# A change to a kernel

A Trainium2 kernel in raw Bass. Each change is traced through the code before it is run; then its result is given, and at the end why.

## The inputs

From the reference program:

~~~python
kernel_name = 'mk_xattn_ffn_d1_seqx_r8_7afb2b'
~~~

The reference program's inputs, by name, type and shape:

~~~text
x: float32 [4, 512, 128]
ctx_1024: float32 [4, 77, 128]
L0_xattn_Wq: float32 [128, 128]
L0_xattn_bq: float32 [128]
L0_xattn_Wk: float32 [128, 128]
L0_xattn_bk: float32 [128]
L0_xattn_Wv: float32 [128, 128]
L0_xattn_bv: float32 [128]
L0_ffn_w1: float32 [8, 512, 128]
L0_ffn_w2: float32 [8, 128, 256]
L0_ffn_router_w: float32 [8, 128]
~~~

## The kernel

This version passes the check below.

~~~python
import concourse.bass as bass
from concourse import mybir
from contextlib import ExitStack
def xattn_moe_kernel(
    nc: bass.Bass,
    x_rows: bass.AP,
    x_cols: bass.AP,
    key_pack: bass.AP,
    proj_pack: bass.AP,
    bv_row: bass.AP,
    w1_cols: bass.AP,
    w2_cols: bass.AP,
    out: bass.AP,
):
    fp32 = mybir.dt.float32
    fp32r = mybir.dt.float32r
    ALU = mybir.AluOpType
    ACT = mybir.ActivationFunctionType
    AX = mybir.AxisListType
    P = 128
    D = 128
    E = w2_cols.shape[1] // (2 * D)
    T = 512
    B = x_cols.shape[1] // T
    J = T // P
    KEYS = (key_pack.shape[1] - D - 2) // B
    S = 2 * E
    EPS = 1e-5
    FAR = 1e30
    BANKS = 2
    SIL = 4
    NY = 16
    NS = 4
    SPLIT_LAG = 10
    OUT_LAG = 12
    CPART = 4
    EP = E // CPART
    ctx = ExitStack()
    with ctx:
        def sb(name, shape, dt=fp32):
            return ctx.enter_context(nc.sbuf_tensor(name, shape, dt))
        def sem(name):
            return ctx.enter_context(nc.semaphore(name))
        x = sb("x", [P, B * J, D])
        xT = sb("xT", [D, B, T])
        kpack = sb("kpack", [D, B * KEYS + D + 2])
        ppack = sb("ppack", [D, 2 * D + E])
        bv = sb("bv", [KEYS, D])
        ctxT = kpack[:, 0:B * KEYS]
        wkT = kpack[:, B * KEYS:B * KEYS + D]
        bk = kpack[:, B * KEYS + D:B * KEYS + D + 1]
        bq = kpack[:, B * KEYS + D + 1:B * KEYS + D + 2]
        wq = ppack[:, 0:D]
        wvT = ppack[:, D:2 * D]
        wrT = ppack[:, 2 * D:2 * D + E]
        ident = sb("ident", [P, P])
        ones = sb("ones", [P, P])
        half_neg = sb("half_neg", [P, J])
        order = sb("order", [P, J, E])
        act_warm = sb("act_warm", [P, 1])
        wq_mean = sb("wq_mean", [D, 1])
        wq_scaled = sb("wq_scaled", [D, D])
        wq_c = sb("wq_c", [D, D])
        bq_rep = sb("bq_rep", [D, P])
        kT = sb("kT", [D, B * KEYS])
        mT = sb("mT", [D, B * KEYS])
        cbias = sb("cbias", [P, B * KEYS])
        v = sb("v", [KEYS, B, D])
        st = sb("st", [P, B * J, 6])
        mv = sb("mv", [P, B * J, 2])
        veps = sb("veps", [P, B * J])
        rstd = sb("rstd", [P, B * J])
        attn = sb("attn", [P, B * J, KEYS])
        nmax = sb("nmax", [P, B * J])
        esum = sb("esum", [P, B * J])
        rsum = sb("rsum", [P, B * J])
        eT = sb("eT", [KEYS, T])
        x2 = sb("x2", [P, J, D])
        st2 = sb("st2", [P, J, 6])
        mv2 = sb("mv2", [P, J, 2])
        veps2 = sb("veps2", [P, J])
        rstd2 = sb("rstd2", [P, J])
        xn2 = sb("xn2", [P, J, D])
        x2T = sb("x2T", [D, B, T])
        xh = sb("xh", [D, 2, T], fp32r)
        xl = sb("xl", [D, 2, T], fp32r)
        wr = sb("wr", [D, 2, E], fp32r)
        w1_hi = sb("w1_hi", [D, E, 4 * P], fp32r)
        w1_lo = sb("w1_lo", [D, E, 4 * P], fp32r)
        w2_hi = sb("w2_hi", [P, E, 2 * D], fp32r)
        w2_lo = sb("w2_lo", [P, E, 2 * D], fp32r)
        w2_raw = sb("w2_raw", [P, E, 2 * D])
        gates = sb("gates", [P, E, T])
        w1_raw = gates[:]
        top = sb("top", [P, J])
        top2 = sb("top2", [P, J])
        first1 = sb("first1", [P, J])
        first2 = sb("first2", [P, J])
        logits = sb("logits", [P, J, E])
        dist = sb("dist", [P, J, E])
        rest = sb("rest", [P, J, E])
        rest0 = sb("rest0", [P, J, E])
        mark1 = sb("mark1", [P, J, E])
        mark2 = sb("mark2", [P, J, E])
        pick1 = sb("pick1", [P, J, E])
        pick2 = sb("pick2", [P, J, E])
        picks = sb("picks", [P, J, E])
        tanh_h = sb("tanh_h", [P, J, E])
        den = sb("den", [P, J, E])
        rden = sb("rden", [P, J, E])
        prob = sb("prob", [P, J, E])
        psum_e = sb("psum_e", [P, J])
        rpsum = sb("rpsum", [P, J])
        probn = sb("probn", [P, J, E])
        comb = sb("comb", [P, E, J])
        combT = sb("combT", [E * J, P])
        silu = sb("silu", [P, SIL, T])
        y = sb("y", [P, NY, T])
        y_hi = sb("y_hi", [P, NS, T], fp32r)
        y_lo = sb("y_lo", [P, NS, T], fp32r)
        out_sb = sb("out_sb", [D, 2, T])
        comb_dram = nc.dram_tensor("comb_scratch", (B, E * J, P), fp32).ap()
        bank = [ctx.enter_context(nc.psum_tensor(f"bank{i}", [P, T], fp32)) for i in range(8)]
        gate_ps = bank[0:2]
        up_ps = bank[2:4]
        out_ps = bank[4]
        bank_e, bank_o, bank_r = bank[5], bank[6], bank[7]
        kT_ps, v_ps, m_ps, cb_ps = bank[0], bank[1], bank[2], bank[3]
        scores_ps = [bank_e, out_ps, bank[1], bank[3]]
        def parts(b):
            return [range(0, J // 2), range(J // 2, J)] if b == 0 else [range(J)]
        def attn_bank(b, j):
            return bank_r if b == 0 and j >= J // 2 else bank_e
        def value_bank(b, j):
            return bank[1] if b == 0 and j >= J // 2 else bank_o
        s_kpack, s_ppack, s_bv = sem("s_kpack"), sem("s_ppack"), sem("s_bv")
        s_rows = [sem(f"s_rows{b}") for b in range(B)]
        s_cols = [sem(f"s_cols{b}") for b in range(B)]
        s_w1 = [sem(f"s_w1_{e}") for e in range(E)]
        s_w2 = [sem(f"s_w2_{e}") for e in range(2)]
        s_ident0, s_ident, s_ones, s_half, s_order = (
            sem("s_ident0"), sem("s_ident"), sem("s_ones"), sem("s_half"), sem("s_order"))
        s_wqmean, s_wqc, s_bqrep = sem("s_wqmean"), sem("s_wqc"), sem("s_bqrep")
        s_kT_ps, s_kT = sem("s_kT_ps"), sem("s_kT")
        s_v_ps, s_v = sem("s_v_ps"), sem("s_v")
        s_m_ps, s_mT = sem("s_m_ps"), sem("s_mT")
        s_cb_ps, s_cbias = sem("s_cb_ps"), sem("s_cbias")
        s_wrhi, s_wrlo = sem("s_wrhi"), sem("s_wrlo")
        s_w1hi, s_w1lo, s_w2hi, s_w2lo = sem("s_w1hi"), sem("s_w1lo"), sem("s_w2hi"), sem("s_w2lo")
        s_st, s_mv, s_veps, s_rstd = sem("s_st"), sem("s_mv"), sem("s_veps"), sem("s_rstd")
        s_score_ps, s_score, s_nmax, s_exp, s_rsum = (
            sem("s_score_ps"), sem("s_score"), sem("s_nmax"), sem("s_exp"), sem("s_rsum"))
        s_eT_ps, s_eT, s_av = sem("s_eT_ps"), sem("s_eT"), sem("s_av")
        s_x2, s_st2, s_mv2, s_veps2, s_rstd2, s_xn2 = (
            sem("s_x2"), sem("s_st2"), sem("s_mv2"), sem("s_veps2"), sem("s_rstd2"), sem("s_xn2"))
        s_x2T_ps, s_x2T, s_xnT_ps, s_xh, s_xl = (
            sem("s_x2T_ps"), sem("s_x2T"), sem("s_xnT_ps"), sem("s_xh"), sem("s_xl"))
        s_logit_ps, s_logits, s_top, s_dist, s_tanh = sem("s_logit_ps"), sem("s_logits"), sem("s_top"), sem("s_dist"), sem("s_tanh")
        s_mark1, s_first1, s_pick1, s_rest0, s_top2, s_rest, s_mark2, s_first2, s_pick2, s_picks = (
            sem("s_mark1"), sem("s_first1"), sem("s_pick1"), sem("s_rest0"), sem("s_top2"), sem("s_rest"),
            sem("s_mark2"), sem("s_first2"), sem("s_pick2"), sem("s_picks"))
        s_den, s_rden, s_prob, s_psum, s_rpsum, s_probn = (
            sem("s_den"), sem("s_rden"), sem("s_prob"), sem("s_psum"), sem("s_rpsum"), sem("s_probn"))
        s_comb, s_combT_ps, s_combT, s_comb_out = (
            sem("s_comb"), sem("s_combT_ps"), sem("s_combT"), sem("s_comb_out"))
        s_gates = [sem(f"s_gates{c}") for c in range(CPART)]
        s_gate, s_up, s_silu, s_y, s_yc, s_yh, s_yl, s_down = (
            sem("s_gate"), sem("s_up"), sem("s_silu"), sem("s_y"), sem("s_yc"), sem("s_yh"), sem("s_yl"),
            sem("s_down"))
        s_final, s_out = sem("s_final"), sem("s_out")
        block = ctx.enter_context(nc.Block())
        KEY_PARTS = [(0, KEYS), (KEYS, B * KEYS)]
        def bcast(ap, n):
            return ap.unsqueeze(2).to_broadcast([P, J, n])
        @block.sync
        def _(sp):
            sp.dma_start(kpack[:], key_pack).then_inc(s_kpack, 16)
            sp.dma_start(xT[:, 0, :], x_cols[:, 0:T]).then_inc(s_cols[0], 16)
            sp.dma_start(bv[:], bv_row.to_broadcast([KEYS, D])).then_inc(s_bv, 16)
            def load_w1(e):
                sp.dma_start(w1_raw[:, e, :], w1_cols[:, e * 4 * P:(e + 1) * 4 * P]).then_inc(s_w1[e], 16)
            def load_w2(part):
                half = E // 2
                sp.dma_start(w2_raw[:, part * half:(part + 1) * half, :],
                             w2_cols[:, part * half * 2 * D:(part + 1) * half * 2 * D]).then_inc(s_w2[part], 16)
            def store(b):
                sp.wait_ge(s_final, b + 1)
                sp.dma_start(out[:, b * T:(b + 1) * T], out_sb[:, b % 2, :]).then_inc(s_out, 16)
            def load_rows(b):
                sp.dma_start(x[:, b * J:(b + 1) * J, :],
                             x_rows[:, b * J * D:(b + 1) * J * D]).then_inc(s_rows[b], 16)
            def load_cols(b):
                sp.dma_start(xT[:, b, :], x_cols[:, b * T:(b + 1) * T]).then_inc(s_cols[b], 16)
            load_rows(1)
            load_w1(0)
            load_rows(2)
            load_rows(3)
            load_cols(1)
            load_w1(1)
            load_cols(2)
            load_cols(3)
            load_w2(0)
            for e in range(2, E):
                load_w1(e)
            load_w2(1)
            for b in range(B):
                sp.wait_ge(s_combT, b + 1)
                sp.dma_start(comb_dram[b, :, :], combT[:]).then_inc(s_comb_out, 16)
                sp.wait_ge(s_comb_out, 16 * (b + 1))
                if b >= 1:
                    sp.wait_ge(s_yc, S * b)
                else:
                    sp.wait_ge(s_w1lo, E)
                for c in range(CPART):
                    src = comb_dram[b, c * EP * J:(c + 1) * EP * J, :].rearrange("r p -> (r p)")
                    sp.dma_start(gates[:, c * EP:(c + 1) * EP, :].rearrange("p e t -> p (e t)"),
                                 src.unsqueeze(0).to_broadcast([P, EP * T])).then_inc(s_gates[c], 16)
                if b >= 1:
                    store(b - 1)
            store(B - 1)
            sp.wait_ge(s_out, 16 * B)
        @block.gpsimd
        def _(pool):
            nc.gpsimd.memset(ident[:], 0.0).then_inc(s_ident0, 1)
            nc.gpsimd.memset(half_neg[:], -0.5).then_inc(s_half, 1)
            pool.wait_ge(s_ident0, 1)
            nc.gpsimd.affine_select(out=ident[:], in_=ident[:], compare_op=ALU.not_equal, fill=1.0, base=0,
                                    pattern=[[-1, P]], channel_multiplier=1).then_inc(s_ident, 1)
            pool.wait_ge(s_half, 1)
            def inverse_std(variance, v_eps, r_std, s_mid, n_mid, s_done, n_done):
                nc.gpsimd.tensor_scalar(v_eps, variance, EPS, None, ALU.add).then_inc(s_mid, n_done)
                pool.wait_ge(s_mid, n_mid)
                nc.gpsimd.tensor_tensor(r_std, v_eps, half_neg[:, 0:n_done], ALU.pow).then_inc(s_done, n_done)
            def first_norm(b):
                r = slice(b * J, (b + 1) * J)
                pool.wait_ge(s_mv, J * (b + 1))
                inverse_std(mv[:, r, 1], veps[:, r], rstd[:, r], s_veps, J * (b + 1), s_rstd, J)
            def second_norm(b):
                if b >= 1:
                    pool.wait_ge(s_xn2, J * b)
                for part in parts(b):
                    r, done = slice(part.start, part.stop), J * b + part.stop
                    pool.wait_ge(s_mv2, done)
                    inverse_std(mv2[:, r, 1], veps2[:, r], rstd2[:, r], s_veps2, done, s_rstd2, len(part))
            def split_w1(e):
                pool.wait_ge(s_w1[e], 16)
                pool.wait_ge(s_w1hi, e + 1)
                nc.gpsimd.tensor_tensor(w1_lo[:, e, :], w1_raw[:, e, :], w1_hi[:, e, :].bitcast(fp32),
                                        ALU.subtract).then_inc(s_w1lo, 1)
            def split_w2(e):
                pool.wait_ge(s_w2[e // (E // 2)], 16)
                pool.wait_ge(s_w2hi, e + 1)
                nc.gpsimd.tensor_tensor(w2_lo[:, e, :], w2_raw[:, e, :], w2_hi[:, e, :].bitcast(fp32),
                                        ALU.subtract).then_inc(s_w2lo, 1)
            first_norm(0)
            first_norm(1)
            first_norm(2)
            first_norm(3)
            split_w1(0)
            second_norm(0)
            for e in range(1, E):
                split_w1(e)
                split_w2(e - 1)
            split_w2(E - 1)
            for b in range(B):
                if b + 1 < B:
                    second_norm(b + 1)
                for s in range(S):
                    g = S * b + s
                    if s % (S // CPART) == 0:
                        pool.wait_ge(s_gates[s // (S // CPART)], 16 * (b + 1))
                    pool.wait_ge(s_y, g + 1)
                    nc.gpsimd.tensor_tensor(y[:, g % NY, :], y[:, g % NY, :], gates[:, s // 2, :],
                                            ALU.mult).then_inc(s_yc, 1)
        @block.scalar
        def _(act):
            act.dma_start(ppack[:], proj_pack).then_inc(s_ppack, 16)
            act.dma_start(x[:, 0:J, :], x_rows[:, 0:J * D]).then_inc(s_rows[0], 16)
            act.wait_ge(s_ones, 1)
            nc.scalar.activation(act_warm[:], ones[:, 0:1], ACT.Exp)
            def move_k(i):
                a, z = KEY_PARTS[i]
                act.wait_ge(s_kT_ps, i + 1)
                nc.scalar.activation(kT[:, a:z], kT_ps[:, a:z], ACT.Identity, bias=bk).then_inc(s_kT, 1)
            def move_keys(i):
                a, z = KEY_PARTS[i]
                act.wait_ge(s_m_ps, i + 1)
                nc.scalar.activation(mT[:, a:z], m_ps[:, a:z], ACT.Copy).then_inc(s_mT, 1)
                act.wait_ge(s_cb_ps, i + 1)
                nc.scalar.activation(cbias[:, a:z], cb_ps[:, a:z], ACT.Copy).then_inc(s_cbias, 1)
            def softmax_exp(b):
                for j in range(b * J, (b + 1) * J):
                    act.wait_ge(s_nmax, j + 1)
                    nc.scalar.activation(attn[:, j, :], attn[:, j, :], ACT.Exp, bias=nmax[:, j:j + 1],
                                         accum_out=esum[:, j:j + 1]).then_inc(s_exp, 1)
            def weights_hi(e):
                act.wait_ge(s_w1[e], 16)
                nc.scalar.activation(w1_hi[:, e, :], w1_raw[:, e, :], ACT.Copy).then_inc(s_w1hi, 1)
                act.wait_ge(s_w2[e // (E // 2)], 16)
                nc.scalar.activation(w2_hi[:, e, :], w2_raw[:, e, :], ACT.Copy).then_inc(s_w2hi, 1)
            def move_eT(b):
                if b >= 1:
                    act.wait_ge(s_av, J * b)
                for part in parts(b):
                    t = slice(part.start * P, part.stop * P)
                    act.wait_ge(s_eT_ps, J * b + part.stop)
                    nc.scalar.activation(eT[:, t], attn_bank(b, part.start)[0:KEYS, t],
                                         ACT.Copy).then_inc(s_eT, len(part))
            def move_x2T(b):
                act.wait_ge(s_x2T_ps, b + 1)
                nc.scalar.activation(x2T[:, b, :], bank_o[:], ACT.Copy).then_inc(s_x2T, 1)
            def round_x(b):
                for part in parts(b):
                    t = slice(part.start * P, part.stop * P)
                    act.wait_ge(s_xnT_ps, J * b + part.stop)
                    nc.scalar.activation(xh[:, b % 2, t], attn_bank(b, part.start)[:, t],
                                         ACT.Copy).then_inc(s_xh, len(part))
            def router_tanh(b):
                act.wait_ge(s_dist, b + 1)
                if b >= 1:
                    act.wait_ge(s_prob, b)
                nc.scalar.activation(tanh_h[:], dist[:], ACT.Tanh, scale=0.5).then_inc(s_tanh, 1)
            def move_combT(b):
                act.wait_ge(s_combT_ps, b + 1)
                if b >= 1:
                    act.wait_ge(s_comb_out, 16 * b)
                nc.scalar.activation(combT[:], bank_r[0:E * J, 0:P], ACT.Copy).then_inc(s_combT, 1)
            def silu_step(g):
                act.wait_ge(s_gate, g + 1)
                if g >= SIL:
                    act.wait_ge(s_y, g - SIL + 1)
                nc.scalar.activation(silu[:, g % SIL, :], gate_ps[g % 2][:], ACT.Silu).then_inc(s_silu, 1)
            def round_y(g):
                act.wait_ge(s_yc, g + 1)
                if g >= NS:
                    act.wait_ge(s_down, g - NS + 1)
                nc.scalar.activation(y_hi[:, g % NS, :], y[:, g % NY, :], ACT.Copy).then_inc(s_yh, 1)
            move_k(0)
            move_keys(0)
            move_k(1)
            softmax_exp(0)
            move_eT(0)
            weights_hi(0)
            move_keys(1)
            move_x2T(0)
            weights_hi(1)
            round_x(0)
            for b in range(1, B):
                softmax_exp(b)
            router_tanh(0)
            for b in range(B):
                for s in range(S):
                    g = S * b + s
                    silu_step(g)
                    if b == 0 and s < E - 2:
                        weights_hi(s + 2)
                    if g >= SPLIT_LAG:
                        round_y(g - SPLIT_LAG)
                    if s == 4:
                        move_combT(b)
                    if b + 1 < B:
                        if s == 1:
                            move_eT(b + 1)
                        if s == 6:
                            move_x2T(b + 1)
                        if s == 9:
                            round_x(b + 1)
                        if s == 12:
                            router_tanh(b + 1)
            for g in range(S * B - SPLIT_LAG, S * B):
                round_y(g)
        @block.vector
        def _(dve):
            nc.vector.memset(ones[:], 1.0).then_inc(s_ones, 1)
            for e in range(E):
                last = nc.vector.memset(order[:, :, e], float(E - e))
            last.then_inc(s_order, 1)
            def first_stats(b):
                dve.wait_ge(s_rows[b], 16)
                for j in range(b * J, (b + 1) * J):
                    nc.vector.bn_stats(st[:, j, :], x[:, j, :]).then_inc(s_st, 1)
                for j in range(b * J, (b + 1) * J):
                    dve.wait_ge(s_st, j + 1)
                    nc.vector.bn_aggr(mv[:, j, :], st[:, j, :]).then_inc(s_mv, 1)
            def centre_wq():
                dve.wait_ge(s_ppack, 16)
                nc.vector.tensor_scalar(wq_scaled[:], wq, 1.0 / D, None, ALU.mult, ALU.add,
                                        accum_out=wq_mean[:]).then_inc(s_wqmean, 1)
                dve.wait_ge(s_kpack, 16)
                dve.wait_ge(s_ones, 1)
                nc.vector.tensor_scalar(bq_rep[:], ones[:], bq, None, ALU.mult).then_inc(s_bqrep, 1)
                dve.wait_ge(s_wqmean, 1)
                nc.vector.tensor_scalar(wq_c[:], wq, wq_mean[:], None, ALU.subtract).then_inc(s_wqc, 1)
            def split_router():
                nc.vector.tensor_copy(wr[:, 0, :], wrT).then_inc(s_wrhi, 1)
                dve.wait_ge(s_wrhi, 1)
                nc.vector.tensor_tensor(wr[:, 1, :], wrT, wr[:, 0, :].bitcast(fp32), ALU.subtract).then_inc(s_wrlo, 1)
            def move_v():
                dve.wait_ge(s_v_ps, 1)
                dve.wait_ge(s_bv, 16)
                nc.vector.tensor_tensor(v[:], v_ps[0:KEYS, :].rearrange("k (b d) -> k b d", d=D),
                                        bv[:].unsqueeze(1).to_broadcast([KEYS, B, D]), ALU.add).then_inc(s_v, 1)
            def scale_scores(b):
                dve.wait_ge(s_score_ps, b + 1)
                dve.wait_ge(s_rstd, J * (b + 1))
                dve.wait_ge(s_cbias, 1 if b == 0 else 2)
                for j in range(J):
                    n = b * J + j
                    nc.vector.scalar_tensor_tensor(
                        out=attn[:, n, :], in0=scores_ps[b][:, j * KEYS:(j + 1) * KEYS], scalar=rstd[:, n:n + 1],
                        in1=cbias[:, b * KEYS:(b + 1) * KEYS], op0=ALU.mult, op1=ALU.add).then_inc(s_score, 1)
                for part in parts(b):
                    r = slice(b * J + part.start, b * J + part.stop)
                    dve.wait_ge(s_score, r.stop)
                    nc.vector.tensor_reduce(nmax[:, r], attn[:, r, :], AX.X, ALU.max,
                                            negate=True).then_inc(s_nmax, len(part))
            def invert_sum(b):
                dve.wait_ge(s_exp, J * (b + 1))
                nc.vector.reciprocal(rsum[:, b * J:(b + 1) * J], esum[:, b * J:(b + 1) * J]).then_inc(s_rsum, 1)
            def attend(b, part):
                dve.wait_ge(s_av, J * b + part.stop)
                dve.wait_ge(s_rsum, b + 1)
                if b >= 1:
                    dve.wait_ge(s_x2T_ps, b)
                for j in part:
                    n = b * J + j
                    nc.vector.scalar_tensor_tensor(
                        out=x2[:, j, :], in0=value_bank(b, j)[:, j * D:(j + 1) * D], scalar=rsum[:, n:n + 1],
                        in1=x[:, n, :], op0=ALU.mult, op1=ALU.add).then_inc(s_x2, 1)
            def second_stats(b, part):
                if b >= 1:
                    dve.wait_ge(s_veps2, J * b)
                for j in part:
                    dve.wait_ge(s_x2, J * b + j + 1)
                    nc.vector.bn_stats(st2[:, j, :], x2[:, j, :]).then_inc(s_st2, 1)
                for j in part:
                    dve.wait_ge(s_st2, J * b + j + 1)
                    nc.vector.bn_aggr(mv2[:, j, :], st2[:, j, :]).then_inc(s_mv2, 1)
            def normalise(b, part):
                dve.wait_ge(s_rstd2, J * b + part.stop)
                if b >= 1:
                    dve.wait_ge(s_xnT_ps, J * b)
                for j in part:
                    nc.vector.tensor_scalar(xn2[:, j, :], x2[:, j, :], mv2[:, j, 0:1], rstd2[:, j:j + 1],
                                            ALU.subtract, ALU.mult).then_inc(s_xn2, 1)
            def split_x(b):
                for part in parts(b):
                    t = slice(part.start * P, part.stop * P)
                    dve.wait_ge(s_xh, J * b + part.stop)
                    nc.vector.tensor_tensor(xl[:, b % 2, t], attn_bank(b, part.start)[:, t],
                                            xh[:, b % 2, t].bitcast(fp32), ALU.subtract).then_inc(s_xl, len(part))
            logit_parts = bank_r[:, 0:J * 2 * E].rearrange("p (j h e) -> p j e h", h=2, e=E)
            def r_logits(b):
                dve.wait_ge(s_logit_ps, b + 1)
                nc.vector.tensor_reduce(logits[:], logit_parts, AX.X, ALU.add).then_inc(s_logits, 1)
            def r_top(b):
                dve.wait_ge(s_logits, b + 1)
                nc.vector.tensor_reduce(top[:], logits[:], AX.X, ALU.max).then_inc(s_top, 1)
            def r_dist(b):
                dve.wait_ge(s_top, b + 1)
                nc.vector.tensor_tensor(dist[:], logits[:], bcast(top[:], E), ALU.subtract).then_inc(s_dist, 1)
            def r_mark1(b):
                dve.wait_ge(s_dist, b + 1)
                nc.vector.scalar_tensor_tensor(out=mark1[:], in0=dist[:], scalar=0.0, in1=order[:],
                                               op0=ALU.is_equal, op1=ALU.mult).then_inc(s_mark1, 1)
            def r_first1(b):
                dve.wait_ge(s_mark1, b + 1)
                nc.vector.tensor_reduce(first1[:], mark1[:], AX.X, ALU.max).then_inc(s_first1, 1)
            def r_pick1(b):
                dve.wait_ge(s_first1, b + 1)
                nc.vector.tensor_tensor(pick1[:], mark1[:], bcast(first1[:], E), ALU.is_equal).then_inc(s_pick1, 1)
            def r_rest0(b):
                dve.wait_ge(s_pick1, b + 1)
                nc.vector.scalar_tensor_tensor(out=rest0[:], in0=pick1[:], scalar=-FAR, in1=dist[:],
                                               op0=ALU.mult, op1=ALU.add).then_inc(s_rest0, 1)
            def r_top2(b):
                dve.wait_ge(s_rest0, b + 1)
                nc.vector.tensor_reduce(top2[:], rest0[:], AX.X, ALU.max).then_inc(s_top2, 1)
            def r_rest(b):
                dve.wait_ge(s_top2, b + 1)
                nc.vector.tensor_tensor(rest[:], rest0[:], bcast(top2[:], E), ALU.is_equal).then_inc(s_rest, 1)
            def r_mark2(b):
                dve.wait_ge(s_rest, b + 1)
                nc.vector.tensor_tensor(mark2[:], rest[:], order[:], ALU.mult).then_inc(s_mark2, 1)
            def r_first2(b):
                dve.wait_ge(s_mark2, b + 1)
                nc.vector.tensor_reduce(first2[:], mark2[:], AX.X, ALU.max).then_inc(s_first2, 1)
            def r_pick2(b):
                dve.wait_ge(s_first2, b + 1)
                nc.vector.tensor_tensor(pick2[:], mark2[:], bcast(first2[:], E), ALU.is_equal).then_inc(s_pick2, 1)
            def r_picks(b):
                dve.wait_ge(s_pick2, b + 1)
                nc.vector.tensor_tensor(picks[:], pick1[:], pick2[:], ALU.add).then_inc(s_picks, 1)
            def r_den(b):
                dve.wait_ge(s_tanh, b + 1)
                nc.vector.tensor_scalar(den[:], tanh_h[:], -1.0, 1.0, ALU.mult, ALU.add).then_inc(s_den, 1)
            def r_rden(b):
                dve.wait_ge(s_den, b + 1)
                nc.vector.reciprocal(rden[:], den[:]).then_inc(s_rden, 1)
            def r_prob(b):
                dve.wait_ge(s_rden, b + 1)
                nc.vector.scalar_tensor_tensor(out=prob[:], in0=tanh_h[:], scalar=1.0, in1=rden[:],
                                               op0=ALU.add, op1=ALU.mult).then_inc(s_prob, 1)
            def r_psum(b):
                dve.wait_ge(s_prob, b + 1)
                nc.vector.tensor_reduce(psum_e[:], prob[:], AX.X, ALU.add).then_inc(s_psum, 1)
            def r_rpsum(b):
                dve.wait_ge(s_psum, b + 1)
                nc.vector.reciprocal(rpsum[:], psum_e[:]).then_inc(s_rpsum, 1)
            def r_probn(b):
                dve.wait_ge(s_rpsum, b + 1)
                nc.vector.tensor_tensor(probn[:], prob[:], bcast(rpsum[:], E), ALU.mult).then_inc(s_probn, 1)
            def r_comb(b):
                dve.wait_ge(s_picks, b + 1)
                dve.wait_ge(s_probn, b + 1)
                if b >= 1:
                    dve.wait_ge(s_combT_ps, b)
                nc.vector.tensor_tensor(comb[:].rearrange("p e j -> p j e"), picks[:], probn[:],
                                        ALU.mult).then_inc(s_comb, 1)
            def multiply(g):
                dve.wait_ge(s_up, g + 1)
                dve.wait_ge(s_silu, g + 1)
                if g >= NY:
                    dve.wait_ge(s_yl, g - NY + 1)
                nc.vector.tensor_tensor(y[:, g % NY, :], up_ps[g % 2][:], silu[:, g % SIL, :],
                                        ALU.mult).then_inc(s_y, 1)
            def split_y(g):
                dve.wait_ge(s_yh, g + 1)
                if g >= NS:
                    dve.wait_ge(s_down, g - NS + 1)
                nc.vector.tensor_tensor(y_lo[:, g % NS, :], y[:, g % NY, :], y_hi[:, g % NS, :].bitcast(fp32),
                                        ALU.subtract).then_inc(s_yl, 1)
            def finish(b):
                dve.wait_ge(s_down, S * (b + 1))
                dve.wait_ge(s_x2T, b + 1)
                if b >= 2:
                    dve.wait_ge(s_out, 16 * (b - 1))
                nc.vector.tensor_tensor(out_sb[:, b % 2, :], out_ps[:], x2T[:, b, :], ALU.add).then_inc(s_final, 1)
            def router_slot(b, slot):
                if slot == 0:
                    r_logits(b)
                    r_top(b)
                    r_dist(b)
                if slot == 1:
                    r_mark1(b)
                    r_first1(b)
                if slot == 2:
                    r_pick1(b)
                    r_den(b)
                    r_rest0(b)
                    r_rden(b)
                if slot == 3:
                    r_top2(b)
                    r_prob(b)
                    r_rest(b)
                    r_psum(b)
                if slot == 4:
                    r_mark2(b)
                    r_rpsum(b)
                    r_first2(b)
                    r_probn(b)
                if slot == 5:
                    r_pick2(b)
                    r_picks(b)
                if slot == 6:
                    r_comb(b)
            centre_wq()
            first_stats(0)
            first_stats(1)
            scale_scores(0)
            first_stats(2)
            move_v()
            first_stats(3)
            invert_sum(0)
            for part in parts(0):
                attend(0, part)
                second_stats(0, part)
            dve.wait_ge(s_order, 1)
            split_router()
            for part in parts(0):
                normalise(0, part)
            scale_scores(1)
            split_x(0)
            for b in range(2, B):
                scale_scores(b)
            for b in range(1, B):
                invert_sum(b)
            for slot in range(7):
                router_slot(0, slot)
            for b in range(B):
                for s in range(S):
                    g = S * b + s
                    multiply(g)
                    if b + 1 < B:
                        if s == 4:
                            second_stats(b + 1, range(J))
                        if s == 8:
                            normalise(b + 1, range(J))
                        if s >= 12:
                            router_slot(b + 1, 2 * (s - 12))
                    if g >= SPLIT_LAG:
                        split_y(g - SPLIT_LAG)
                    if b + 1 < B:
                        if s == 3:
                            attend(b + 1, range(J))
                        if s == 10:
                            split_x(b + 1)
                        if 12 <= s < 15:
                            router_slot(b + 1, 2 * (s - 12) + 1)
                    if b >= 1 and s == OUT_LAG - 1:
                        finish(b - 1)
            for g in range(S * B - SPLIT_LAG, S * B):
                split_y(g)
            finish(B - 1)
        @block.tensor
        def _(pe):
            def project_keys(i):
                a, z = KEY_PARTS[i]
                nc.tensor.matmul(kT_ps[:, a:z], wkT, ctxT[:, a:z], start=True, stop=True).then_inc(s_kT_ps, 1)
            def fold_query(i):
                a, z = KEY_PARTS[i]
                pe.wait_ge(s_kT, i + 1)
                if i >= 1:
                    pe.wait_ge(s_mT, i)
                    pe.wait_ge(s_cbias, i)
                nc.tensor.matmul(m_ps[:, a:z], wq_c[:], kT[:, a:z], start=True, stop=True).then_inc(s_m_ps, 1)
                nc.tensor.matmul(cb_ps[:, a:z], bq_rep[:], kT[:, a:z], start=True, stop=True).then_inc(s_cb_ps, 1)
            def project_values():
                for b in range(B):
                    last = nc.tensor.matmul(v_ps[0:KEYS, b * D:(b + 1) * D], ctxT[:, b * KEYS:(b + 1) * KEYS], wvT,
                                            start=True, stop=True)
                last.then_inc(s_v_ps, 1)
            def score(b):
                pe.wait_ge(s_cols[b], 16)
                pe.wait_ge(s_mT, 1 if b == 0 else 2)
                for j in range(J):
                    last = nc.tensor.matmul(scores_ps[b][:, j * KEYS:(j + 1) * KEYS], xT[:, b, j * P:(j + 1) * P],
                                            mT[:, b * KEYS:(b + 1) * KEYS], start=True, stop=True)
                last.then_inc(s_score_ps, 1)
            def transpose_attn(b):
                if b >= 1:
                    pe.wait_ge(s_xl, J * b)
                for j in range(J):
                    pe.wait_ge(s_exp, J * (b if b == 0 else b + 1) + (j + 1 if b == 0 else 0))
                    nc.tensor.transpose(attn_bank(b, j)[0:KEYS, j * P:(j + 1) * P], attn[:, b * J + j, :],
                                        ident[:]).then_inc(s_eT_ps, 1)
            def weigh_values(b):
                pe.wait_ge(s_v, 1)
                if b >= 1:
                    pe.wait_ge(s_x2T, b)
                for part in parts(b):
                    pe.wait_ge(s_eT, J * b + part.stop)
                    for j in part:
                        nc.tensor.matmul(value_bank(b, j)[:, j * D:(j + 1) * D], eT[:, j * P:(j + 1) * P], v[:, b, :],
                                         start=True, stop=True).then_inc(s_av, 1)
            def transpose_x2(b):
                pe.wait_ge(s_x2, J * (b + 1))
                for j in range(J):
                    last = nc.tensor.transpose(bank_o[:, j * P:(j + 1) * P], x2[:, j, :], ident[:])
                last.then_inc(s_x2T_ps, 1)
            def transpose_xn(b):
                for part in parts(b):
                    pe.wait_ge(s_xn2, J * b + part.stop)
                    for j in part:
                        nc.tensor.transpose(attn_bank(b, j)[:, j * P:(j + 1) * P], xn2[:, j, :],
                                            ident[:]).then_inc(s_xnT_ps, 1)
            def route(b):
                pe.wait_ge(s_xl, J * (b + 1))
                pe.wait_ge(s_wrlo, 1)
                if b >= 1:
                    pe.wait_ge(s_combT, b)
                for j in range(J):
                    o = bank_r[:, j * 2 * E:(j + 1) * 2 * E]
                    t = slice(j * P, (j + 1) * P)
                    nc.tensor.matmul(o, xh[:, b % 2, t], wr[:].rearrange("d h e -> d (h e)"), start=True, stop=False)
                    last = nc.tensor.matmul(o[:, 0:E], xl[:, b % 2, t], wr[:, 0, :], start=False, stop=True)
                last.then_inc(s_logit_ps, 1)
            def transpose_comb(b):
                pe.wait_ge(s_comb, b + 1)
                nc.tensor.transpose(bank_r[0:E * J, 0:P], comb[:].rearrange("p e j -> p (e j)"),
                                    ident[:]).then_inc(s_combT_ps, 1)
            def expand(b, s):
                g = S * b + s
                e, h = s // 2, s % 2
                if s == 0:
                    pe.wait_ge(s_xl, J * (b + 1))
                if b == 0:
                    pe.wait_ge(s_w1lo, e + 1)
                    if s == 1:
                        pe.wait_ge(s_score, 4 * J)
                for o, at, free, done in ((gate_ps[g % 2], 2 * h, s_silu, s_gate), (up_ps[g % 2], 2 * h + 1, s_y, s_up)):
                    if g >= BANKS:
                        pe.wait_ge(free, g - BANKS + 1)
                    c = slice(at * P, (at + 1) * P)
                    nc.tensor.matmul(o[:], w1_hi[:, e, c], xh[:, b % 2, :], start=True, stop=False)
                    nc.tensor.matmul(o[:], w1_hi[:, e, c], xl[:, b % 2, :], start=False, stop=False)
                    nc.tensor.matmul(o[:], w1_lo[:, e, c], xh[:, b % 2, :], start=False, stop=True).then_inc(done, 1)
            def contract(g):
                b, s = g // S, g % S
                e, h = s // 2, s % 2
                pe.wait_ge(s_yl, g + 1)
                if b == 0:
                    pe.wait_ge(s_w2lo, e + 1)
                if s == 0:
                    if b >= 1:
                        pe.wait_ge(s_final, b)
                c = slice(h * D, (h + 1) * D)
                nc.tensor.matmul(out_ps[:], w2_hi[:, e, c], y_hi[:, g % NS, :], start=s == 0, stop=False)
                nc.tensor.matmul(out_ps[:], w2_hi[:, e, c], y_lo[:, g % NS, :], start=False, stop=False)
                nc.tensor.matmul(out_ps[:], w2_lo[:, e, c], y_hi[:, g % NS, :], start=False,
                                 stop=s == S - 1).then_inc(s_down, 1)
            pe.wait_ge(s_kpack, 16)
            project_keys(0)
            pe.wait_ge(s_wqc, 1)
            fold_query(0)
            score(0)
            project_keys(1)
            project_values()
            pe.wait_ge(s_ident, 1)
            transpose_attn(0)
            weigh_values(0)
            fold_query(1)
            score(1)
            transpose_x2(0)
            transpose_xn(0)
            pe.wait_ge(s_x2, J)
            score(2)
            route(0)
            score(3)
            for b in range(B):
                for s in range(S):
                    g = S * b + s
                    expand(b, s)
                    if g >= OUT_LAG:
                        contract(g - OUT_LAG)
                    if s == 4:
                        transpose_comb(b)
                    if b + 1 < B:
                        if s == 1:
                            transpose_attn(b + 1)
                        if s == 3:
                            weigh_values(b + 1)
                        if s == 6:
                            transpose_x2(b + 1)
                        if s == 9:
                            transpose_xn(b + 1)
                        if s == 11:
                            route(b + 1)
            for g in range(S * B - OUT_LAG, S * B):
                contract(g)
def kernel(**inputs):
    import numpy as np
    import concourse.bacc as bacc
    from concourse.bass_utils import run_bass_kernel_spmd
    x = np.asarray(inputs["x"])
    context = np.asarray(inputs["ctx_1024"])
    B, T, D = x.shape
    w1 = np.asarray(inputs["L0_ffn_w1"])
    w2 = np.asarray(inputs["L0_ffn_w2"])
    E = w1.shape[0]
    P = 128
    tokens = x.reshape(B * T, D)
    arrays = {
        "x_rows": tokens.reshape(B * T // P, P, D).transpose(1, 0, 2).reshape(P, -1),
        "x_cols": tokens.T,
        "key_pack": np.concatenate([context.reshape(-1, D).T, np.asarray(inputs["L0_xattn_Wk"]).T,
                                    np.asarray(inputs["L0_xattn_bk"])[:, None],
                                    np.asarray(inputs["L0_xattn_bq"])[:, None]], axis=1),
        "proj_pack": np.concatenate([np.asarray(inputs["L0_xattn_Wq"]), np.asarray(inputs["L0_xattn_Wv"]).T,
                                     np.asarray(inputs["L0_ffn_router_w"]).T], axis=1),
        "bv_row": np.asarray(inputs["L0_xattn_bv"])[None, :],
        "w1_cols": w1.reshape(E, 2, 2, P, D).transpose(4, 0, 2, 1, 3).reshape(D, -1),
        "w2_cols": w2.reshape(E, D, 2, P).transpose(3, 0, 2, 1).reshape(P, -1),
    }
    arrays = {name: np.ascontiguousarray(a) for name, a in arrays.items()}
    nc = bacc.Bacc("TRN2", target_bir_lowering=False, num_devices=1)
    args = {name: nc.dram_tensor(name, a.shape, mybir.dt.from_np(a.dtype), kind="ExternalInput").ap()
            for name, a in arrays.items()}
    out = nc.dram_tensor("out", (D, B * T), mybir.dt.float32, kind="ExternalOutput").ap()
    xattn_moe_kernel(nc, out=out, **args)
    r = run_bass_kernel_spmd(nc, [arrays], core_ids=[0])
    return np.ascontiguousarray(r.results[0]["out"].T).reshape(B, T, D)
~~~

## The check

Each version is built for the chip and then run in the instruction-level simulator with its race detector on. The run must end, and the outputs must be finite and agree with the reference within bounds. A version can fail by a data race, a semaphore race, a deadlock, NaN or inf, wrong values, a read of memory that it has not written, or a refusal by the build. The simulator fills memory that was never written with NaN and refuses most reads of bytes that still belong to an earlier tile.

## Change 1, to the kernel above

~~~diff
--- before.py
+++ after.py
@@ -34,6 +34,7 @@
     SPLIT_LAG = 10
     OUT_LAG = 12
     CPART = 4
+    NORM_AT = 4
     EP = E // CPART
     ctx = ExitStack()
     with ctx:
@@ -255,15 +256,17 @@
             first_norm(0)
             first_norm(1)
             first_norm(2)
+            second_norm(0)
             first_norm(3)
             split_w1(0)
-            second_norm(0)
             for e in range(1, E):
                 split_w1(e)
                 split_w2(e - 1)
+                if e == NORM_AT:
+                    second_norm(1)
             split_w2(E - 1)
             for b in range(B):
-                if b + 1 < B:
+                if 1 <= b < B - 1:
                     second_norm(b + 1)
                 for s in range(S):
                     g = S * b + s
@@ -309,12 +312,11 @@
             def move_x2T(b):
                 act.wait_ge(s_x2T_ps, b + 1)
                 nc.scalar.activation(x2T[:, b, :], bank_o[:], ACT.Copy).then_inc(s_x2T, 1)
-            def round_x(b):
-                for part in parts(b):
-                    t = slice(part.start * P, part.stop * P)
-                    act.wait_ge(s_xnT_ps, J * b + part.stop)
-                    nc.scalar.activation(xh[:, b % 2, t], attn_bank(b, part.start)[:, t],
-                                         ACT.Copy).then_inc(s_xh, len(part))
+            def round_x(b, part):
+                t = slice(part.start * P, part.stop * P)
+                act.wait_ge(s_xnT_ps, J * b + part.stop)
+                nc.scalar.activation(xh[:, b % 2, t], attn_bank(b, part.start)[:, t],
+                                     ACT.Copy).then_inc(s_xh, len(part))
             def router_tanh(b):
                 act.wait_ge(s_dist, b + 1)
                 if b >= 1:
@@ -340,18 +342,22 @@
             move_k(1)
             softmax_exp(0)
             move_eT(0)
+            move_keys(1)
             weights_hi(0)
-            move_keys(1)
+            softmax_exp(1)
+            first, second = parts(0)
+            round_x(0, first)
+            round_x(0, second)
+            softmax_exp(2)
+            softmax_exp(3)
             move_x2T(0)
             weights_hi(1)
-            round_x(0)
-            for b in range(1, B):
-                softmax_exp(b)
-            router_tanh(0)
             for b in range(B):
                 for s in range(S):
                     g = S * b + s
                     silu_step(g)
+                    if g == 0:
+                        router_tanh(0)
                     if b == 0 and s < E - 2:
                         weights_hi(s + 2)
                     if g >= SPLIT_LAG:
@@ -364,7 +370,7 @@
                         if s == 6:
                             move_x2T(b + 1)
                         if s == 9:
-                            round_x(b + 1)
+                            round_x(b + 1, range(J))
                         if s == 12:
                             router_tanh(b + 1)
             for g in range(S * B - SPLIT_LAG, S * B):
@@ -443,12 +449,11 @@
                 for j in part:
                     nc.vector.tensor_scalar(xn2[:, j, :], x2[:, j, :], mv2[:, j, 0:1], rstd2[:, j:j + 1],
                                             ALU.subtract, ALU.mult).then_inc(s_xn2, 1)
-            def split_x(b):
-                for part in parts(b):
-                    t = slice(part.start * P, part.stop * P)
-                    dve.wait_ge(s_xh, J * b + part.stop)
-                    nc.vector.tensor_tensor(xl[:, b % 2, t], attn_bank(b, part.start)[:, t],
-                                            xh[:, b % 2, t].bitcast(fp32), ALU.subtract).then_inc(s_xl, len(part))
+            def split_x(b, part):
+                t = slice(part.start * P, part.stop * P)
+                dve.wait_ge(s_xh, J * b + part.stop)
+                nc.vector.tensor_tensor(xl[:, b % 2, t], attn_bank(b, part.start)[:, t],
+                                        xh[:, b % 2, t].bitcast(fp32), ALU.subtract).then_inc(s_xl, len(part))
             logit_parts = bank_r[:, 0:J * 2 * E].rearrange("p (j h e) -> p j e h", h=2, e=E)
             def r_logits(b):
                 dve.wait_ge(s_logit_ps, b + 1)
@@ -570,27 +575,29 @@
             scale_scores(0)
             first_stats(2)
             move_v()
-            first_stats(3)
             invert_sum(0)
             for part in parts(0):
                 attend(0, part)
                 second_stats(0, part)
+            first_stats(3)
+            first, second = parts(0)
+            normalise(0, first)
+            scale_scores(1)
+            normalise(0, second)
+            split_x(0, first)
+            scale_scores(2)
+            split_x(0, second)
+            scale_scores(3)
             dve.wait_ge(s_order, 1)
             split_router()
-            for part in parts(0):
-                normalise(0, part)
-            scale_scores(1)
-            split_x(0)
-            for b in range(2, B):
-                scale_scores(b)
             for b in range(1, B):
                 invert_sum(b)
-            for slot in range(7):
-                router_slot(0, slot)
             for b in range(B):
                 for s in range(S):
                     g = S * b + s
                     multiply(g)
+                    if b == 0 and s < 7:
+                        router_slot(0, s)
                     if b + 1 < B:
                         if s == 4:
                             second_stats(b + 1, range(J))
@@ -604,7 +611,7 @@
                         if s == 3:
                             attend(b + 1, range(J))
                         if s == 10:
-                            split_x(b + 1)
+                            split_x(b + 1, range(J))
                         if 12 <= s < 15:
                             router_slot(b + 1, 2 * (s - 12) + 1)
                     if b >= 1 and s == OUT_LAG - 1:
@@ -718,19 +725,20 @@
             project_values()
             pe.wait_ge(s_ident, 1)
             transpose_attn(0)
+            fold_query(1)
             weigh_values(0)
-            fold_query(1)
             score(1)
+            score(3)
+            pe.wait_ge(s_x2, J)
+            score(2)
             transpose_x2(0)
             transpose_xn(0)
-            pe.wait_ge(s_x2, J)
-            score(2)
-            route(0)
-            score(3)
             for b in range(B):
                 for s in range(S):
                     g = S * b + s
                     expand(b, s)
+                    if g == 0:
+                        route(0)
                     if g >= OUT_LAG:
                         contract(g - OUT_LAG)
                     if s == 4:
~~~

### Trace

1. The hunks in order:
   - A new constant `NORM_AT = 4`.
   - Pool: `second_norm(0)` moves before `first_norm(3)`, and `second_norm(1)` moves into the split loop at e == 4. Touches veps2, rstd2, s_veps2, s_rstd2.
   - ACT: `round_x` takes a part. `move_keys(1)` moves before `weights_hi(0)`. `softmax_exp(1..3)` interleave with `round_x(0, ...)`. `router_tanh(0)` moves behind `silu_step(0)`.
   - DVE: `split_x` takes a part. `first_stats(3)` moves later. `normalise`, `scale_scores` and `split_x` interleave. The seven `router_slot(0, slot)` calls move into the main loop at s = 0..6.
   - PE: `fold_query(1)` moves before `weigh_values(0)`. The order becomes score(1), score(3), score(2), transposes. `route(0)` moves behind `expand(0, 0)`. Touches banks 0 to 7, s_score_ps and s_logit_ps.

2. Pool start. `second_norm(0)` needs s_mv2 = 2, then 4. Those come from `second_stats(0, part)`, which DVE issues after `first_stats(2)`, `move_v`, `invert_sum(0)` and `attend`. None of these needs `first_norm(3)`. `first_norm(3)` then needs s_mv = 16 from `first_stats(3)`, which stands after the attends and before `normalise(0, first)`. No cycle. At b = 1 and b = 2 the main loop calls `second_norm(2)` and `second_norm(3)`, so each batch is normalised once.

3. Does scoring 3 before 2 let `scale_scores(2)` read bank1 early? It waits `s_score_ps >= 3`, and the third increment now comes from score(3). DVE passes `split_x(0, first)` first, which waits s_xh = 2. ACT reaches that after `s_xnT_ps >= 2`, posted by `transpose_xn(0)`, which PE issues after score(2). The Trainium skill (TensorE: Matmul & The Clock Gate) says matmuls start and complete in program order, so score(2) has landed. That chain closes it. `scale_scores(3)` waits for 4, which covers every score.

4. Score(2) writes bank1, which also holds v_ps and `value_bank(0, 2..3)`. `pe.wait_ge(s_x2, J)` still precedes it. All four attends are complete at 4, and v_ps was read by `move_v` before them on DVE and published by s_v, which `weigh_values` waits for. Closed.

5. Score(3) writes bank3, which is `cb_ps`. Who read it last? ACT `move_keys(1)` copies `cb_ps[:, a:z]` in its second activation, and that copy posts s_cbias = 2. Score(3) waits only for `s_cols[3]` and `s_mT >= 2`, and s_mT = 2 is posted by the activation before it. `fold_query(1)` waited for s_cbias = 1 only. `weigh_values(0)` waits for s_eT, posted before `move_keys(1)`. Formerly score(3) followed `route(0)`, whose s_xl wait came after DVE's s_cbias = 2. That cover has gone. Columns KEYS to 4·KEYS overlap, so ACT's read and PE's write are unordered. Whether they overlap in time depends on how long the four matmuls of score(1) take. This is a WAR fault with a possible bank conflict.

6. Prologue handshake. `scale_scores(1)` needs s_cbias = 2 from ACT, which follows `move_eT(0)` and the earlier `fold_query(1)`. This is reachable. `softmax_exp(1)` needs s_nmax = 8, then `round_x(0, first)` needs two transposes. `normalise(0, second)` does not wait for ACT. `split_x(0, first)` feeds `scale_scores(2)` and so `softmax_exp(2)`, after both rounds. All of it moves.

7. `expand(0, 0)` waits for s_xl = 4 and s_w1lo = 1, and writes banks 0 and 2. kT_ps and m_ps were read by ACT before `round_x`, so s_xl covers them. `route(0)` then writes bank7 after s_xl = 4, and the last reader of bank7 was `split_x`. `router_tanh(0)` sits after `silu_step(0)`, whose gate comes from `expand(0, 0)`. DVE slot 0 follows `multiply(0)`, so s_dist = 1 is reachable.

8. First trips of the main loop, b = 0. DVE runs `multiply(0)` and slot 0, then `multiply(1)` and slot 1, up to `multiply(4)` and slot 4. Comb is produced only in slot 6: `if slot == 6: r_comb(b)`. It is called at s = 6, after `multiply(5)` and `multiply(6)`.

9. Does anything need comb sooner? PE still has `if s == 4: transpose_comb(b)`, which waits `pe.wait_ge(s_comb, b + 1)`, that is 1. It stands after `expand(0, 4)` and before `expand(0, 5)`. At that point s_gate = s_up = 5.

10. DVE at s = 5 begins with `multiply(5)`, which waits `s_up >= 6`. That increment is the last matmul of `expand(0, 5)`, queued on PE behind the transpose. `r_comb(0)` lies behind `multiply(5)` on DVE. PE waits for DVE's s_comb and DVE waits for PE's s_up. No other instruction increments s_up or s_comb. In the earlier order all seven slots ran before the loop.

11. ACT does not break the ring. At s = 4 it runs `silu_step(4)` and `weights_hi(6)`, then `move_combT(0)` waits for s_combT_ps = 1, also PE's blocked transpose. SP waits for s_combT = 1. Pool's `second_norm(1)` at e = 4 needs s_mv2 = 8 from `second_stats(1)` at DVE s = 4. Its inputs are `attend(1)` at s = 3 and the transposes and values PE issued at s = 1 and 3, so that step finishes, but the engine later has no s_y or gates that could release PE.

12. Remaining places: `round_x(b + 1, range(J))` and `split_x(b + 1, range(J))` match the single part for b >= 1. The pool move has no later clash with rstd2, since `s_xn2 >= 4` is waited for first.

13. Weighing: the circle between s_comb and s_up holds on every schedule and depends on no timing. The bank3 read against score(3) lies earlier in the run and may be reported instead, yet score(1) stands between the two in time. The forecast is a run that stops with PE at `transpose_comb(0)` and DVE at `multiply(5)`, with the unordered bank3 access as the runner-up.

Verdict before the run: it deadlocks (chance of passing: 2 in 100).

### Result

The version failed with a data race.

~~~text
PsumBankConflict: PSUM bank conflict (core 0): PE WRITE(bank3) and the earlier Activation READ(bank3) both use PSUM bank 3, partitions 0-31, and nothing orders them: the earlier instruction is Activation instruction #15 and engine PE is only synchronized with Activation instructions through #14.
Prior Instruction I-381 : ACT Activation wait:S[s_cb_ps]>=2 out=[dt.float32@cbias_set+77:[[308, 128], [1, 231]]] in=[dt.float32@bank3_set+77:[[512, 128], [1, 231]], 0, 1, 0] func=ActivationFunctionType.Copy  update:S[s_cbias]++1
Current Instruction I-1773 :  PE Matmult wait:S[s_mT]>=2 out=[dt.float32@bank3_set:[[512, 128], [1, 77]]] in=[dt.float32@mT_set+231:[[308, 128], [1, 77]], dt.float32@xT_set+1536:[[2048, 128], [1, 128]]] start_tensor_calc=True stop_tensor_calc=True tile_size=(128, 128) tile_position=(0, 0) 
~~~

## Trying a fix

Step 5 found the bank3 fault: PE's `score(3)` matmul waits for `s_mT` 2, while the Activation copy of `cb_ps`, instruction #15, posts `s_cbias` and PE is synchronized only through #14. Step 10's ring between `s_comb` and `s_up` must be opened too, with step 11's `move_combT(0)`.

~~~diff
--- before.py
+++ after.py
@@ -363,5 +363,5 @@
                     if g >= SPLIT_LAG:
                         round_y(g - SPLIT_LAG)
-                    if s == 4:
+                    if s == (6 if b == 0 else 4):
                         move_combT(b)
                     if b + 1 < B:
@@ -729,4 +729,5 @@
             weigh_values(0)
             score(1)
+            pe.wait_ge(s_cbias, 2)
             score(3)
             pe.wait_ge(s_x2, J)
@@ -742,5 +743,5 @@
                     if g >= OUT_LAG:
                         contract(g - OUT_LAG)
-                    if s == 4:
+                    if s == (6 if b == 0 else 4):
                         transpose_comb(b)
                     if b + 1 < B:
~~~

The second `s_cbias` increment ends the last Activation read of bank3, and nothing before it on ACT needs `score(3)`. At s = 6, `expand(0, 6)` and `silu_step(6)` precede both moved waits, so `multiply(6)` and `r_comb(0)` can run. No gate is needed before `round_y(0)` at g = 10. `route(1)` still waits for `s_combT`. The remaining risk is another fault in the prologue, such as the swapped score counts. Chance of passing: 88 in 100.

The patched version passed the check.

The run confirms that the patched version passes with the bank3 read ordered before `score(3)` and the comb steps moved to s = 6; it was not run on a chip. The wait cures the reported fault. The wait was not tested alone, nor the two comb hunks without it, so no run showed the deadlock or that those two hunks are needed. For b = 0 the comb transpose and `move_combT(0)` now stand two steps later, and `score(2)` too stands behind the new wait.

## Why change 1 failed

PSUM is guarded by bank and quadrant, as the Trainium skill (PSUM — Partial Sum Buffer) says: on a chip, a TensorE write and a ScalarE read there at once raise `PSUM_COLLISION` and can return wrong data. No run shows whether the two meet in time. Before the change, `route(0)` stood first, and the s_xl increments that it waits for are posted after `scale_scores(1)` on DVE, which waits for the second s_cbias increment.

The trace in hindsight. Step 5 reached the exact pair and the lost cover. Step 13 went wrong in ranking it below the deadlock because "score(1) stands between the two in time". The checker asks whether anything orders the two accesses, not how far apart they fall. No wait in score(1) covers the copy that posts s_cbias = 2, so its four matmuls supply no order. Score(3) is also issued before the main loop, so its fault is met before PE can reach `transpose_comb(0)`. Both facts were printed.

Step 5 is also loose in resting on overlapping columns: the first conflicting write covers columns 0 to 76, is disjoint from the read and conflicts by bank.

The deadlock of steps 9 and 10 holds by the code, though no run showed it, because the race stopped the simulation first. In the patched version PE and ACT wait for comb's result at s = 6 when b = 0, after the steps that `multiply(6)` needs.

To carry over. When a reorder moves a PSUM write ahead of instructions that waited, check that the remaining waits cover every earlier access that another engine makes to the same bank and quadrant, and not only the instruction just before such an access. Rank such a missing order by its place in the program, ahead of a deadlock met later.
